# A change to a kernel

A Trainium2 kernel in raw Bass. Each change is traced through the code before it is run; then its result is given, and at the end why.

## The inputs

From the reference program:

~~~python
kernel_name = 'mk_xattn_ffn_d2_seqx_r8_e70cd4'
~~~

The reference program's inputs, by name, type and shape:

~~~text
x: float32 [8, 128, 128]
ctx_1024: float32 [8, 128, 128]
mask_BxSxS2_ik1: int32 [8, 128, 128]
mask_1x1xSxS2_ik1: int32 [1, 1, 128, 128]
L0_xattn_Wq: float32 [128, 128]
L0_xattn_Wk: float32 [128, 128]
L0_xattn_Wv: float32 [128, 128]
L0_xattn_Wo: float32 [128, 128]
L0_ffn_w_gate: float32 [512, 128]
L0_ffn_w_up: float32 [512, 128]
L0_ffn_w_down: float32 [128, 512]
L1_xattn_Wq: float32 [8, 8]
L1_xattn_Wk: float32 [8, 8]
L1_xattn_Wv: float32 [8, 8]
L1_xattn_Wo: float32 [128, 128]
L1_xattn_bo: float32 [128]
L1_ffn_W1: float32 [8, 256, 128]
L1_ffn_b1: float32 [8, 256]
L1_ffn_W2: float32 [8, 128, 256]
L1_ffn_b2: float32 [8, 128]
L1_ffn_Wg: float32 [8, 128]
L1_ffn_bg: float32 [8]
~~~

## The kernel

This version passes the check below. Parts that the changes do not touch are left out, as marked.

~~~python
from contextlib import ExitStack
import concourse.bass as bass
from concourse import mybir
F32 = mybir.dt.float32
BF16 = mybir.dt.bfloat16
I32 = mybir.dt.int32
ALU = mybir.AluOpType
ACT = mybir.ActivationFunctionType
AX = mybir.AxisListType
P = 128
NB = 8
H, DH = 16, 8
UNITS = 2 * NB
GROUPS = H // 2
# ... lines 15 to 17 left out
MROWS = ROWS + 6
INNER = 512
E, HID = 8, 256
ZCH = E * HID // P
MASKED = -(2.0 ** 100)
EPS = 1e-5
ROUND = 12582912.0
# ... lines 25 to 75 stand in the diff
        def sb(name, shape, dt=F32):
            return ctx.enter_context(nc.sbuf_tensor(name, shape, dt))
        def sem(name):
            return ctx.enter_context(nc.semaphore(name))
        banks = {k: [ctx.enter_context(nc.psum_tensor(f"ps_{k}{i}", [P, 512], F32))
                     for i in range(2 if k in "AB" else 1)] for k in "ABPQOX"}
        full = {k: sem(f"full_{k}") for k in banks}
        free = {k: sem(f"free_{k}") for k in banks}
        def psum(name, u, i=0):
            bank, n = where[name, u, i]
            return banks[bank][n % len(banks[bank])]
        def wait_free(eng, name, u, i=0):
            bank, n = where[name, u, i]
            if n + 1 > len(banks[bank]):
                eng.wait_ge(free[bank], n + 1 - len(banks[bank]))
        def wait_full(eng, name, u, i=0):
            bank, n = where[name, u, i]
            eng.wait_ge(full[bank], n + 1)
        def wait_done(eng, name, u, i=0):
            bank, n = where[name, u, i]
            eng.wait_ge(free[bank], n + 1)
# ... lines 97 to 112 left out
        wf_q = sb("wf_q", [P, 3, INNER], BF16)
        wf_t = sb("wf_t", [P, INNER])
# ... lines 115 to 117 left out
        wf_gu = sb("wf_gu", [P, 2])
        w1_sb = sb("w1_sb", [P, ZCH, P])
        w2_sb = sb("w2_sb", [P, ZCH, P])
# ... lines 121 to 132 stand in the diff
        st6 = sb("st6", [P, 4, 2, 6])
        mv = sb("mv", [P, 4, 2, 2])
        hv = sb("hv", [P, 4, 2, 1])
# ... lines 136 to 138 left out
        xT = sb("xT", [P, 2, P])
# ... lines 140 to 146 left out
        kblk = sb("kblk", [P, 2, GROUPS, 2, P], BF16)
# ... lines 148 to 153 left out
        attn = sb("attn", [P, 2, H, DH])
        aT_sb = sb("aT_sb", [P, 2, P])
        fs = sb("fs", [P, 2, 16])
        xr = sb("xr", [P, 2, P])
# ... lines 158 to 163 stand in the diff
        hq = sb("hq", [P, 2, INNER], BF16)
        hqT = sb("hqT", [P, 2, 4, P], BF16)
        mxT = sb("mxT", [P, 2, P])
        lg = sb("lg", [P, 2, 10, E])
        ls = sb("ls", [P, 2, 12])
        comb = sb("comb", [P, 2, E])
        hid = sb("hid", [P, 2, ZCH, P])
        yc = sb("yc", [P, E, P])
        ysum = sb("ysum", [P, 2, P])
        out_sb = sb("out_sb", [P, 2, P])
        s_cst, s_x, s_ctx, s_w0, s_mask, s_w1, s_wf, s_moe = [
            sem(n) for n in ("cst_in", "x_in", "ctx_in", "w0_in", "mask_in", "w1_in", "wf_in", "moe_in")]
        const_ready = sem("const_ready")
        mask_ready = sem("mask_ready")
        wsum_ready, wmean_ready, wq_ready = sem("wsum_ready"), sem("wmean_ready"), sem("wq_ready")
        b2_ready = sem("b2_ready")
        stats_ready = [sem(f"stats_ready{k}") for k in range(4)]
        rstd_ready = [sem(f"rstd_ready{k}") for k in range(4)]
        xh_ready = [sem(f"xh_ready{k}") for k in range(4)]
# ... lines 183 to 189 stand in the diff
        def ln(kind, u):
            return {"attn": 2 * (u // NB), "ffn": 1, "moe": 3}[kind], u % NB
        block = ctx.enter_context(nc.Block())
        @block.sync
        def _(sp):
            sp.dma_start(x_sb[:, 0, :], x[0]).then_inc(s_x, 16)
            sp.dma_start(cst_sb[:, :], cst).then_inc(s_cst, 16)
            sp.dma_start(ctx_sb[:, :, :], ctxT).then_inc(s_ctx, 16)
            sp.dma_start(wq_sb[0][:, :], w0q).then_inc(s_w0, 16)
            sp.dma_start(wkv_sb[0][:, :], w0kv).then_inc(s_w0, 16)
            sp.dma_start(x_sb[:, 1:NB, :], x[1:NB].rearrange("b t d -> t b d")).then_inc(s_x, 16)
            sp.dma_start(m0_i[:, :, :], mask0.rearrange("b q k -> q b k")).then_inc(s_mask, 16)
            sp.dma_start(m0T_i[:, :, :], mask0T).then_inc(s_mask, 16)
            sp.dma_start(m1_i[:, :], mask1).then_inc(s_mask, 16)
            sp.dma_start(m1T_i[:, :], mask1T).then_inc(s_mask, 16)
            sp.dma_start(wo_sb[0][:, :], w0o).then_inc(s_w0, 16)
            sp.dma_start(wf_sb[:, 0, :], wg).then_inc(s_wf, 16)
            sp.dma_start(wf_sb[:, 1, :], wu).then_inc(s_wf, 16)
            sp.dma_start(wf_sb[:, 2, :], wd).then_inc(s_wf, 16)
            for dst, src in ((wq_sb[1], w1q), (wkv_sb[1], w1kv), (wo_sb[1], w1o),
                             (bo_sb, bo.partition_broadcast(P))):
                sp.dma_start(dst[:, :], src).then_inc(s_w1, 16)
# ... lines 212 to 218 stand in the diff
                sp.wait_ge(out_ready, b + 1)
                sp.dma_start(out[b], out_sb[:, b % 2, :]).then_inc(s_out[b % 2], 16)
            for half in s_out:
                sp.wait_ge(half, 8 * NB)
        @block.gpsimd
        def _(pool):
            done = [0]
            def chain(ins):
                done[0] += 1
                ins.then_inc(pool_done, 1)
                pool.wait_ge(pool_done, done[0])
# ... lines 230 to 239 stand in the diff
                pool.tensor_scalar(dst, src, 0.0, MASKED, ALU.is_equal, ALU.mult).then_inc(mask_ready, 1)
            def rstd(kind, u):
                k, b = ln(kind, u)
                i = b % 2
                h, y, t = hv[:, k, i, 0:1], ry[:, k, i, :], rt[:, k, i, :]
                pool.wait_ge(stats_ready[k], b + 1)
                chain(pool.tensor_scalar(h, mv[:, k, i, 1:2], EPS, 0.5, ALU.add, ALU.mult))
                chain(pool.tensor_scalar(y[:, 0:1].bitcast(I32), h.bitcast(I32), -0.5, MAGIC, ALU.mult, ALU.add))
                for s in range(3):
                    chain(pool.tensor_scalar(t[:, s:s + 1], y[:, s:s + 1], y[:, s:s + 1], h, ALU.mult, ALU.mult))
                    last = pool.tensor_scalar(y[:, s + 1:s + 2], t[:, s:s + 1], 1.5, y[:, s:s + 1], ALU.subtract, ALU.mult)
# ... lines 251 to 266 stand in the diff
        @block.tensor
        def _(pe):
            def filled(mm, name, u, i=0):
                mm.then_inc(full[where[name, u, i][0]], 1)
            def maxima_scores(n, i):
                l, b = n // NB, n % NB
                o = psum("max", n, i)
                if i == 0:
                    wait_done(pe, "qs", n)
# ... lines 276 to 286 left out
            def shifted_scores(n, i):
                l, b = n // NB, n % NB
                o = psum("exp", n, i)
                if i == 0:
                    wait_done(pe, "qb", n)
                wait_free(pe, "exp", n, i)
# ... lines 293 to 304 left out
            def qkv(n):
# ... lines 306 to 311 left out
                wait_free(pe, "qkv", n)
                o = psum("qkv", n)
                pe.matmul(o[:, P:3 * P], ctx_sb[:, b, :], wkv_sb[l][:, :], start=True, stop=True)
                wait_done(pe, "xT", n)
# ... lines 316 to 322 left out
            def weighted_values(n):
                wait_free(pe, "pv", n)
                pe.wait_ge(v_ready, n + 1)
                wait_done(pe, "exp", n, 3)
# ... lines 327 to 332 left out
            def turn_outputs(n):
                wait_free(pe, "oT", n)
                wait_done(pe, "pv", n)
                o = psum("oT", n)
                for g in range(4):
                    mm = pe.transpose(o[:, g * P:(g + 1) * P], oT_sb[:, n % 2, g * P:(g + 1) * P], ident)
                filled(mm, "oT", n)
            def project(n):
                wait_free(pe, "wo", n)
# ... lines 342 to 354 stand in the diff
                o = psum("hT", b)[:, 0:256].bitcast(BF16)
                for c in range(4):
                    mm = pe.transpose(o[:, c * P:(c + 1) * P], hq[:, b % 2, c * P:(c + 1) * P], id_b[:, :])
                filled(mm, "hT", b)
            def down(b):
                wait_free(pe, "down", b)
                wait_done(pe, "hT", b)
# ... lines 362 to 365 left out
            def logits(b):
                if b == 0:
                    pe.wait_ge(s_moe, 96)
                wait_free(pe, "logit", b)
                wait_done(pe, "mxT", b)
                filled(pe.matmul(psum("logit", b)[:, 0:E], mxT[:, b % 2, :], gT_sb[:, :], start=True, stop=True), "logit", b)
            def hidden(b, i):
                wait_free(pe, "z", b, i)
                for c in range(4):
                    mm = pe.matmul(psum("z", b, i)[:, c * P:(c + 1) * P], w1_sb[:, 4 * i + c, :], mxT[:, b % 2, :],
                                   start=True, stop=True)
                filled(mm, "z", b, i)
            def experts(b, i):
                if b == 0 and i == 0:
                    pe.wait_ge(b2_ready, 1)
# ... lines 381 to 388 stand in the diff
                    mm = pe.matmul(o[:, e * P:(e + 1) * P], hid[:, b % 2, c, :], w2_sb[:, c, :],
                                   start=False, stop=(c == 8 * i + 7))
# ... lines 391 to 397 stand in the diff
                    k, b = ln("attn", u)
                    pe.wait_ge(xh_ready[k], b + 1)
                    turn("xT", u, xh[:, k, b % 2, :], ident)
                if name == "fxT":
                    pe.wait_ge(xq_ready, u + 1)
                    turn("fxT", u, xq[:, u % 2, :], id_b[:, :], BF16)
                if name == "mxT":
# ... lines 405 to 410 left out
                if name == "qs":
                    pe.wait_ge(qst_ready, u + 1)
                    stack("qs", u, qst[:, u % 3, :, :], ROWS)
                if name == "qb":
                    pe.wait_ge(mpart_ready, u + 1)
                    stack("qb", u, qst[:, u % 3, :, :], MROWS)
                if name == "pv": weighted_values(u)
                if name == "oT": turn_outputs(u)
                if name == "aT":
# ... lines 420 to 426 stand in the diff
                if name == "z": hidden(u, i)
                if name == "y": experts(u, i)
                if name == "qkv" and u == 0:
                    pe.wait_ge(wsum_ready, 3)
                    pe.wait_ge(const_ready, 5)
                    pe.wait_ge(dve_done, 2)
                    pe.matmul(banks["X"][0][:, 0:3], ones[:, :], wf_sum[:, :], start=True, stop=True).then_inc(wmean_ready, 1)
        @block.scalar
        def _(act):
            def freed(ins, name, u, i=0):
                ins.then_inc(free[where[name, u, i][0]], 1)
# ... lines 438 to 441 left out
            def high_parts(n):
                wait_full(act, "qkv", n)
                o = psum("qkv", n)
                if n >= 3:
                    act.wait_ge(full["Q"], where["qb", n - 3, 0][1] + 1)
                if n >= 2:
                    act.wait_ge(full["Q"], where["ks", n - 2, 0][1] + 1)
                if n == 0:
                    act.wait_ge(const_ready, 5)
# ... lines 451 to 455 left out
                if n >= 5:
                    act.wait_ge(full["O"], where["pv", n - 5, 0][1] + 1)
                act.activation(v_sb[:, n % 5, :, 0:DH], o[:, 2 * P:3 * P].rearrange("p (h d) -> p h d", h=H),
                               ACT.Copy).then_inc(v_ready, 1)
            def exps(n, i):
                wait_full(act, "exp", n, i)
                if n >= 2 and i == 0:
                    act.wait_ge(full["O"], where["pv", n - 2, 0][1] + 1)
                ins = act.activation(probs[:, n % 2, 4 * i:4 * i + 4, :],
                                     psum("exp", n, i)[:, :].rearrange("p (h k) -> p h k", h=4),
                                     ACT.Exp, scale=ATTN_SCALE[n // NB])
                freed(ins, "exp", n, i)
            def relu(b, i):
                wait_full(act, "z", b, i)
                if b >= 2 and i == 0:
                    act.wait_ge(full["A"], where["y", b - 2, 1][1] + 1)
                for c in range(4):
# ... lines 473 to 479 stand in the diff
                        act.wait_ge(full["P"], where["qkv", u - 2, 0][1] + 1)
                    evacuate(xT[:, u % 2, :], "xT", u, psum("xT", u)[:, 0:P])
                if name == "fxT":
                    if u >= 2:
                        act.wait_ge(full["A"], where["up", u - 2, 0][1] + 1)
                    evacuate(xqT[:, u % 2, :], "fxT", u, psum("fxT", u)[:, 0:P // 2].bitcast(BF16))
                if name == "mxT":
                    if u >= 2:
                        act.wait_ge(full["B"], where["z", u - 2, 3][1] + 1)
                    evacuate(mxT[:, u % 2, :], "mxT", u, psum("mxT", u)[:, 0:P])
                if name == "qkv": high_parts(u)
                if name == "ks":
                    if u >= 5:
                        act.wait_ge(full["B"], where["exp", u - 5, 3][1] + 1)
                    evacuate(kT[0:MROWS, u % 5, :, :].rearrange("p g k -> p (g k)"), "ks", u,
                             psum("ks", u)[0:MROWS, :].bitcast(BF16))
                if name == "pv":
                    if u >= 2:
                        act.wait_ge(full["O"], where["oT", u - 2, 0][1] + 1)
                    if u == 0:
                        act.wait_ge(const_ready, 5)
                    evacuate(oT_sb[:, u % 2, :], "pv", u, psum("pv", u)[:, :])
                if name == "aT":
# ... lines 503 to 521 stand in the diff
        def _(dve):
            done = [0]
            def mark(ins):
# ... lines 525 to 527 left out
            def chain(ins):
                dve.wait_ge(dve_done, mark(ins))
            def freed(ins, name, u, i=0):
# ... lines 531 to 536 stand in the diff
                dve.bn_aggr(mv[:, k, b % 2, :], st6[:, k, b % 2, :]).then_inc(stats_ready[k], 1)
            def normalise(kind, u):
                k, b = ln(kind, u)
                dve.wait_ge(rstd_ready[k], b + 1)
                if b >= 2:
                    if k in (0, 2):
                        dve.wait_ge(full["P"], where["xT", u - 2, 0][1] + 1)
                    if k == 3:
                        dve.wait_ge(full["P"], where["mxT", u - 2, 0][1] + 1)
                ins = dve.tensor_scalar(xh[:, k, b % 2, :], x_sb[:, b, :], mv[:, k, b % 2, 0:1], ry[:, k, b % 2, 3:4],
                                        ALU.subtract, ALU.mult)
                ins.then_inc(xh_ready[k], 1)
            def low_parts(n):
# ... lines 550 to 555 left out
                ins = dve.tensor_tensor(grp(kr[:, i, :]), grp(o[:, P:2 * P]), kk[:, :, PAIR:2 * PAIR], ALU.subtract)
                freed(ins, "qkv", n)
                wait_done(dve, "qkv", n)
# ... lines 559 to 562 left out
                dve.tensor_tensor(st[:, :, 2 * PAIR:3 * PAIR], grp(qr[:, i, :]), st[:, :, 0:PAIR],
                                  ALU.subtract).then_inc(qst_ready, 1)
                dve.tensor_tensor(kk[:, :, 5 * PAIR:6 * PAIR], grp(kr[:, i, :]), kk[:, :, 0:PAIR],
                                  ALU.subtract).then_inc(kst_ready, 1)
            def key_blocks(n):
                wait_done(dve, "ks", n)
                if n >= 2:
                    dve.wait_ge(full["A"], where["max", n - 2, 3][1] + 1)
                for j in range(2):
                    ins = dve.tensor_scalar(kblk[0:ROWS, n % 2, :, j, :], kT[0:ROWS, n % 5, :, :],
                                            cst_sb[0:ROWS, C_SEL + j:C_SEL + j + 1], None, ALU.mult)
                ins.then_inc(kblk_ready, 1)
            def query_blocks(n):
                wait_full(dve, "qb", n)
                if n >= 2:
                    dve.wait_ge(full["B"], where["exp", n - 2, 3][1] + 1)
                src = psum("qb", n)[0:MROWS, :].bitcast(BF16).rearrange("p (g k) -> p g k", g=GROUPS)
                for j in range(2):
                    ins = dve.tensor_scalar(qblk[0:MROWS, n % 2, :, j, :], src,
                                            cst_sb[0:MROWS, C_SEL + j:C_SEL + j + 1], None, ALU.mult)
                freed(ins, "qb", n)
            def query_stack(n):
                wait_full(dve, "qs", n)
                if n >= 2:
                    dve.wait_ge(full["A"], where["max", n - 2, 3][1] + 1)
                ins = dve.tensor_copy(qT[0:ROWS, n % 2, :, :].rearrange("p g k -> p (g k)"),
                                      psum("qs", n)[0:ROWS, :].bitcast(BF16))
                freed(ins, "qs", n)
            def maxima(n, i):
                wait_full(dve, "max", n, i)
                ins = dve.tensor_reduce(mx[:, n % 2, 4 * i:4 * i + 4],
# ... lines 594 to 599 stand in the diff
                m = [hd(nm[:, i, c, :]) for c in range(3)]
                chain(dve.tensor_scalar(nm[:, i, 0, :], mx[:, i, :], -1.0, None, ALU.mult))
                chain(dve.tensor_copy(st[:, :, :, 0], m[0]))
                chain(dve.tensor_tensor(m[1], m[0], st[:, :, :, 0], ALU.subtract))
                chain(dve.tensor_copy(st[:, :, :, 1], m[1]))
                dve.tensor_tensor(st[:, :, :, 2], m[1], st[:, :, :, 1], ALU.subtract).then_inc(mpart_ready, 1)
            def divide(n):
                wait_full(dve, "oT", n)
                o = psum("oT", n)[:, :].rearrange("p (h r) -> p h r", h=H)
                i = n % 2
                chain(dve.reciprocal(rden[:, i, :].unsqueeze(2), o[:, :, DH:DH + 1]))
                if n >= 2:
                    dve.wait_ge(full["O"], where["aT", n - 2, 0][1] + 1)
                ins = dve.tensor_tensor(attn[:, i, :, :], o[:, :, 0:DH],
                                        rden[:, i, :].unsqueeze(2).broadcast_to([P, H, DH]), ALU.mult)
                freed(ins, "oT", n)
            def add_attention(n):
                b = n % NB
                wait_full(dve, "wo", n)
                if n >= NB:
                    dve.wait_ge(xb_ready, b + 1)
                res = x_sb[:, b, :] if n < NB else xb_sb[:, b, :]
                ins = dve.tensor_tensor(x_sb[:, b, :], psum("wo", n)[:, 0:P], res, ALU.add)
                freed(ins, "wo", n)
                wait_done(dve, "wo", n)
            def quantise_x(b):
# ... lines 626 to 632 left out
                dve.tensor_scalar(f(4), f(1), wf_gu[:, 0:1], None, ALU.mult).then_inc(c_ready, 1)
                dve.tensor_scalar(f(5), f(1), f(1), wf_gu[:, 1:2], ALU.mult, ALU.mult)
                chain(dve.reciprocal(f(2), f(1)))
                chain(dve.tensor_scalar(f(3), f(2), QMAX, None, ALU.mult))
                chain(dve.tensor_scalar(xr[:, i, :], xh[:, 1, i, :], f(3), ROUND, ALU.mult, ALU.add))
# ... lines 638 to 650 stand in the diff
                i = b % 2
                f = lambda c: fs[:, i, c:c + 1]
                wait_done(dve, "up", b)
                chain(dve.tensor_reduce(f(7), z2[:, i, :], AX.X, ALU.max, apply_absolute_value=True))
                chain(dve.tensor_scalar(f(8), f(7), f(5), EPS, ALU.mult, ALU.max))
                dve.tensor_scalar(f(13), f(8), wf_mean[:, 2:3], 1.0 / QMAX, ALU.mult, ALU.mult)
                chain(dve.reciprocal(f(10), f(8)))
                chain(dve.tensor_scalar(f(11), f(10), QMAX, f(5), ALU.mult, ALU.mult))
                chain(dve.tensor_scalar(hr[:, :], z2[:, i, :], f(11), ROUND, ALU.mult, ALU.add))
                if b >= 2:
                    dve.wait_ge(full["X"], where["hT", b - 2, 0][1] + 1)
                dve.tensor_scalar(hq[:, i, :], hr[:, :], ROUND, QMAX, ALU.subtract, ALU.min).then_inc(hq_ready, 1)
            def add_ffn(b):
                wait_full(dve, "down", b)
                ins = dve.scalar_tensor_tensor(out=x_sb[:, b, :], in0=psum("down", b)[:, 0:P], scalar=fs[:, b % 2, 13:14],
                                               in1=x_sb[:, b, :], op0=ALU.mult, op1=ALU.add)
                freed(ins, "down", b)
                wait_done(dve, "down", b)
            def top2(b):
# ... lines 670 to 672 left out
                wait_full(dve, "logit", b)
                if b == 0:
                    dve.wait_ge(s_moe, 96)
                ins = dve.tensor_tensor(L(0), psum("logit", b)[:, 0:E], gb_sb[:, :], ALU.add)
                freed(ins, "logit", b)
                wait_done(dve, "logit", b)
# ... lines 679 to 688 left out
                dve.tensor_scalar(s(4), s(2), s(0), None, ALU.subtract).then_inc(d_ready, 1)
            def combine(b):
                i = b % 2
                L = lambda c: lg[:, i, c, :]
                s = lambda c: ls[:, i, c:c + 1]
                dve.wait_ge(e_ready, b + 1)
                chain(dve.tensor_scalar(s(6), s(5), 1.0, None, ALU.add))
                chain(dve.reciprocal(s(7), s(6)))
                chain(dve.tensor_scalar(s(8), s(5), s(7), None, ALU.mult))
                chain(dve.tensor_scalar(L(8), L(2), s(7), None, ALU.mult))
                chain(dve.scalar_tensor_tensor(out=comb[:, i, :], in0=L(5), scalar=s(8), in1=L(8),
                                               op0=ALU.mult, op1=ALU.add))
            def weigh(b, i):
                wait_full(dve, "y", b, i)
                ins = dve.tensor_tensor(yc[:, 4 * i:4 * i + 4, :], psum("y", b, i)[:, :].rearrange("p (e o) -> p e o", e=4),
                                        comb[:, b % 2, 4 * i:4 * i + 4].unsqueeze(2).broadcast_to([P, 4, P]), ALU.mult)
                freed(ins, "y", b, i)
                if i == 0:
                    return
                wait_done(dve, "y", b, i)
                chain(dve.tensor_reduce(ysum[:, b % 2, :], yc[:, :, :].rearrange("p e o -> p o e"), AX.X, ALU.add))
                if b >= 2:
                    dve.wait_ge(s_out[b % 2], 16 * (b // 2))
                dve.tensor_tensor(out_sb[:, b % 2, :], ysum[:, b % 2, :], x_sb[:, b, :], ALU.add).then_inc(out_ready, 1)
            def ternary_weights():
                dve.wait_ge(wmean_ready, 1)
                chain(dve.tensor_scalar(wf_mean[:, :], banks["X"][0][:, 0:3], 1.0 / (P * INNER), EPS, ALU.mult, ALU.max))
                chain(dve.reciprocal(wf_inv[:, :], wf_mean[:, :]))
                dve.tensor_scalar(wf_gu[:, 0:1], wf_mean[:, 0:1], 0.5 / QMAX, None, ALU.mult)
                chain(dve.tensor_scalar(wf_gu[:, 1:2], wf_mean[:, 0:1], wf_mean[:, 1:2], 0.5 / QMAX / QMAX, ALU.mult, ALU.mult))
                for k in range(3):
                    if k:
                        dve.wait_ge(wq_ready, k)
                    chain(dve.tensor_scalar(wf_t[:, :], wf_sb[:, k, :], wf_inv[:, k:k + 1], ROUND, ALU.mult, ALU.add))
                    chain(dve.tensor_scalar(wf_t[:, :], wf_t[:, :], ROUND, 1.0, ALU.subtract, ALU.min))
                    dve.tensor_scalar(wf_q[:, k, :], wf_t[:, :], -1.0, None, ALU.max).then_inc(wq_ready, 1)
# ... lines 725 to 734 stand in the diff
            stats("attn", 0)
            dve.wait_ge(s_wf, 48)
            for k in range(3):
# ... lines 738 to 781 stand in the diff
    import numpy as np
    import concourse.bacc as bacc
    from concourse.bass_utils import run_bass_kernel_spmd
    a = {k: np.asarray(v) for k, v in inputs.items()}
# ... lines 786 to 790 left out
    cst = np.zeros((P, C_N), np.float32)
    cst[:, C_ID:C_ID + P] = np.eye(P)
# ... lines 793 to 798 stand in the diff
        "mask0": a["mask_BxSxS2_ik1"],
        "mask0T": a["mask_BxSxS2_ik1"].transpose(2, 0, 1),
# ... lines 801 to 810 left out
        "wu": a["L0_ffn_w_up"].T,
        "wd": a["L0_ffn_w_down"].T.reshape(INNER // P, P, P).transpose(1, 0, 2).reshape(P, INNER),
# ... lines 813 to 819 stand in the diff
    }
    nc = bacc.Bacc("TRN2", target_bir_lowering=False, num_devices=1)
    arrays, args = {}, []
    for name in _ORDER:
        v = np.ascontiguousarray(data[name])
        arrays[f"in_{name}"] = v
        args.append(nc.dram_tensor(f"in_{name}", v.shape, mybir.dt.from_np(v.dtype), kind="ExternalInput").ap())
    args.append(nc.dram_tensor("out_y", (NB, P, P), F32, kind="ExternalOutput").ap())
# ... lines 828 to 830 left out
~~~

## The check

Each version is built for the chip and then run in the instruction-level simulator with its race detector on. The run must end, and the outputs must be finite and agree with the reference within bounds. A version can fail by a data race, a semaphore race, a deadlock, NaN or inf, wrong values, a read of memory that it has not written, or a refusal by the build. The simulator fills memory that was never written with NaN and refuses most reads of bytes that still belong to an earlier tile.

## Change 1, to the kernel above

~~~diff
--- before.py
+++ after.py
@@ -25,51 +25,43 @@
 MAGIC = -554214945.0
 QMAX = 127.0
 ATTN_SCALE = (DH ** -0.5, P ** -0.5)
-SLOTS = UNITS + 6
-C_ID, C_SEL, C_W8 = 0, P, P + 2
-C_N = P + 2 + E
-def timeline():
-    order = []
-    for t in range(SLOTS):
-        p, a, q, s, o = t, t - 1, t - 2, t - 3, t - 4
-        f1, f2, m1, m2 = t - 5, t - 6, t - 13, t - 14
-        ok = lambda u: 0 <= u < UNITS
-        okb = lambda u: 0 <= u < NB
-        for beat in range(4):
-            if ok(a): order.append(("A", "max", a, beat))
-            if ok(s): order.append(("B", "exp", s, beat))
-            if beat == 0:
-                if ok(p): order.append(("P", "xT", p, 0))
-                if ok(o): order.append(("O", "pv", o, 0))
-                if okb(m1): order.append(("P", "mxT", m1, 0))
-                if okb(f1): order.append(("P", "fxT", f1, 0))
-                if okb(m2): order.append(("A", "y", m2, 0))
-            if beat == 1:
-                if ok(p): order.append(("P", "qkv", p, 0))
-                if ok(q): order.append(("Q", "qb", q, 0))
-                if ok(o): order.append(("O", "oT", o, 0))
-                if okb(f2): order.append(("X", "hT", f2, 0))
-                if okb(m1): order.append(("X", "logit", m1, 0))
-                if okb(m1): order.append(("B", "z", m1, 0))
-                if okb(m2): order.append(("A", "y", m2, 1))
-            if beat == 2:
-                if ok(o): order.append(("O", "aT", o, 0))
-                if ok(p): order.append(("Q", "ks", p, 0))
-                if okb(f1): order.append(("A", "gate", f1, 0))
-                if okb(f1): order.append(("A", "up", f1, 0))
-                if okb(m1): order.append(("B", "z", m1, 1))
-            if beat == 3:
-                if ok(p): order.append(("Q", "qs", p, 0))
-                if ok(o): order.append(("O", "wo", o, 0))
-                if okb(f2): order.append(("X", "down", f2, 0))
-                if okb(m1): order.append(("B", "z", m1, 2))
-                if okb(m1): order.append(("B", "z", m1, 3))
-    return order
+BANK = {"max": "A", "gate": "B", "up": "A", "y": "A", "exp": "B", "z": "B", "xT": "P", "qkv": "P", "fxT": "P",
+        "mxT": "P", "qb": "Q", "ks": "Q", "qs": "Q", "pv": "O", "oT": "O", "aT": "O", "wo": "O",
+        "hT": "X", "down": "X", "logit": "X"}
+PER_BATCH = ("fxT", "gate", "up", "hT", "down", "mxT", "logit", "z", "y")
+C_ID, C_SEL, C_W8, C_R12, C_R2 = 0, P, P + 2, P + 2 + E, P + 3 + E
+C_N = P + 4 + E
+START = (13.0, 20.0)
+PE_AT = (
+    {"xT": 0, "qkv": 2, "ks": 7, "qs": 8, "max": (12, 13.2, 14.4, 15.6), "qb": 20, "exp": (23, 24.2, 25.4, 26.6),
+     "pv": 31, "oT": 33, "aT": 35, "wo": 37, "fxT": 45, "gate": 46.5, "up": 48, "hT": 53, "down": 55},
+    {"xT": 0, "qkv": 2, "ks": 7, "qs": 8, "max": (12, 13.2, 14.4, 15.6), "qb": 20, "exp": (23, 24.2, 25.4, 26.6),
+     "pv": 31, "oT": 33, "aT": 35, "wo": 37, "mxT": 43, "logit": 45, "z": (46, 47.5, 49, 50.5), "y": (52, 54)},
+)
+DVE_LAG, ACT_LAG = 0.5, 0.5
+DVE_AT = (
+    {"stats": -8, "norm": -4, "kblk": 8.5, "parts": 17, "fstats": 38, "fnorm": 42, "qx": 42.5, "z1": 48.2,
+     "qh": 50},
+    {"stats": -44, "norm": -4, "kblk": 8.5, "parts": 17, "fstats": 38, "fnorm": 42, "top": 46, "comb": 48},
+)
+ACT_AT = ({}, {"e": 47})
+def timeline(at, lag=0.0, extra=None):
+    steps = []
+    for n in range(UNITS):
+        layer = n // NB
+        start = n * START[0] if layer == 0 else NB * START[0] + (n - NB) * START[1]
+        for name, when in at[layer].items():
+            for i, w in enumerate(when if isinstance(when, tuple) else (when,)):
+                steps.append((start + w + lag, name, n, i))
+        for name, when in (extra[layer] if extra else {}).items():
+            steps.append((start + when, name, n, 0))
+    return [s[1:] for s in sorted(steps)]
 def build(nc, x, ctxT, mask0, mask0T, mask1, mask1T, w0q, w0kv, w0o, w1q, w1kv, w1o, bo,
           wg, wu, wd, m1T, mb1, m2T, mb2, gT, gb, cst, out):
-    order = timeline()
     count, where = {}, {}
-    for bank, name, u, i in order:
+    for name, n, i in timeline(PE_AT):
+        bank = BANK[name]
+        u = n % NB if name in PER_BATCH else n
         where[name, u, i] = (bank, count.get(bank, 0))
         count[bank] = count.get(bank, 0) + 1
     with ExitStack() as ctx:
@@ -121,12 +113,13 @@
         b1_sb = sb("b1_sb", [P, ZCH])
         b2_sb = sb("b2_sb", [P, E * P])
         b2_f = sb("b2_f", [P, E * P])
-        b2_p = sb("b2_p", [P, 3, E * P], BF16)
+        b2_h = sb("b2_h", [P, E * P], BF16)
+        b2_p = sb("b2_p", [P, E * P], BF16)
         gT_sb = sb("gT_sb", [P, E])
         gb_sb = sb("gb_sb", [P, E])
         cst_sb = sb("cst_sb", [P, C_N])
         id_b = sb("id_b", [P, P], BF16)
-        row0 = sb("row0", [P, P], BF16)
+        rows3 = sb("rows3", [P, P], BF16)
         ones = sb("ones", [P, P])
         ident = cst_sb[:, C_ID:C_ID + P]
         w8 = cst_sb[:, C_W8:C_W8 + E]
@@ -158,6 +151,7 @@
         xq = sb("xq", [P, 2, P], BF16)
         xqT = sb("xqT", [P, 2, P], BF16)
         th = sb("th", [P, INNER])
+        gate_sb = sb("gate_sb", [P, INNER])
         z1 = sb("z1", [P, INNER])
         z2 = sb("z2", [P, 2, INNER])
         hr = sb("hr", [P, INNER])
@@ -183,7 +177,7 @@
         xb_ready = sem("xb_ready")
         v_ready, qst_ready, kst_ready, kblk_ready, mpart_ready = [
             sem(n) for n in ("v_ready", "qst_ready", "kst_ready", "kblk_ready", "mpart_ready")]
-        c_ready, xq_ready, th_ready, hq_ready = [sem(n) for n in ("c_ready", "xq_ready", "th_ready", "hq_ready")]
+        c_ready, xq_ready, z1_ready, hq_ready = [sem(n) for n in ("c_ready", "xq_ready", "z1_ready", "hq_ready")]
         d_ready, e_ready, out_ready = sem("d_ready"), sem("e_ready"), sem("out_ready")
         s_out = [sem("out_stored0"), sem("out_stored1")]
         dve_done, pool_done, act_done = sem("dve_done"), sem("pool_done"), sem("act_done")
@@ -212,7 +206,7 @@
             sp.dma_start(w1_sb[:, :, :], m1T).then_inc(s_moe, 16)
             sp.dma_start(w2_sb[:, :, :], m2T).then_inc(s_moe, 16)
             sp.dma_start(b1_sb[:, :], mb1).then_inc(s_moe, 16)
-            sp.dma_start(b2_sb[0:1, :], mb2).then_inc(s_moe, 16)
+            sp.dma_start(b2_sb[0:3, :], mb2.partition_broadcast(3)).then_inc(s_moe, 16)
             sp.dma_start(gT_sb[:, :], gT).then_inc(s_moe, 16)
             sp.dma_start(gb_sb[:, :], gb.partition_broadcast(P)).then_inc(s_moe, 16)
             for b in range(NB):
@@ -230,10 +224,10 @@
             pool.memset(ones[:, :], 1.0).then_inc(const_ready, 1)
             pool.memset(kst[:, :, :, ROWS:MROWS], 1.0).then_inc(const_ready, 1)
             pool.memset(v_sb[:, :, :, DH:DH + 1], 1.0).then_inc(const_ready, 1)
-            pool.memset(row0[:, :], 0.0)
-            pool.memset(b2_p[:, :, :], 0.0).then_inc(const_ready, 1)
+            pool.memset(rows3[:, :], 0.0)
+            pool.memset(b2_p[:, :], 0.0).then_inc(const_ready, 1)
             pool.wait_ge(const_ready, 4)
-            pool.memset(row0[0:1, :], 1.0).then_inc(const_ready, 1)
+            pool.memset(rows3[0:3, :], 1.0).then_inc(const_ready, 1)
             pool.wait_ge(s_mask, 64)
             for dst, src in ((m0_b, m0_i), (m0T_b, m0T_i), (m1_b, m1_i), (m1T_b, m1T_i)):
                 dst, src = (dst[:, :], src[:, :]) if len(dst.shape) == 2 else (dst[:, :, :], src[:, :, :])
@@ -251,16 +245,13 @@
                     if s < 2:
                         chain(last)
                 last.then_inc(rstd_ready[k], 1)
-            for t in range(-1, SLOTS):
-                if 0 <= t + 1 < NB:
-                    rstd("attn", t + 1)
-                if 0 <= t - 4 < NB:
-                    rstd("ffn", t - 4)
-                if 0 <= t - 12 < NB:
-                    rstd("moe", t - 12)
-                if 0 <= t - 6 < NB:
-                    rstd("attn", t - 6 + NB)
-                    b = t - 6
+            for name, n, _ in timeline(({}, {}), 0, DVE_AT):
+                b = n % NB
+                if name == "stats":
+                    rstd("attn", n)
+                if name == "fstats":
+                    rstd("ffn" if n < NB else "moe", b)
+                if name == "stats" and n >= NB:
                     if b == 0:
                         pool.wait_ge(s_w1, 64)
                     pool.tensor_tensor(xb_sb[:, b, :], x_sb[:, b, :], bo_sb[:, :], ALU.add).then_inc(xb_ready, 1)
@@ -342,13 +333,13 @@
                 wait_done(pe, "aT", n)
                 filled(pe.matmul(psum("wo", n)[:, 0:P], aT_sb[:, n % 2, :], wo_sb[n // NB][:, :],
                                  start=True, stop=True), "wo", n)
-            def gate_up(b):
+            def gate_up(name, b):
                 if b == 0:
                     pe.wait_ge(wq_ready, 3)
                 wait_done(pe, "fxT", b)
-                for k, name in enumerate(("gate", "up")):
-                    wait_free(pe, name, b)
-                    filled(pe.matmul(psum(name, b)[:, :], xqT[:, b % 2, :], wf_q[:, k, :], start=True, stop=True), name, b)
+                wait_free(pe, name, b)
+                k = ("gate", "up").index(name)
+                filled(pe.matmul(psum(name, b)[:, :], xqT[:, b % 2, :], wf_q[:, k, :], start=True, stop=True), name, b)
             def turn_hidden(b):
                 wait_free(pe, "hT", b)
                 pe.wait_ge(hq_ready, b + 1)
@@ -381,8 +372,7 @@
                     pe.wait_ge(const_ready, 5)
                 wait_free(pe, "y", b, i)
                 o = psum("y", b, i)
-                for part in range(3):
-                    pe.matmul(o[:, :], row0[:, :], b2_p[:, part, i * 512:(i + 1) * 512], start=(part == 0), stop=False)
+                pe.matmul(o[:, :], rows3[:, :], b2_p[:, i * 512:(i + 1) * 512], start=True, stop=False)
                 wait_done(pe, "z", b, 2 * i + 1)
                 for c in range(8 * i, 8 * i + 8):
                     e = c // 2 - 4 * i
@@ -391,7 +381,8 @@
                 filled(mm, "y", b, i)
             pe.wait_ge(s_cst, 16)
             pe.wait_ge(dve_done, 1)
-            for bank, name, u, i in order:
+            for name, n, i in timeline(PE_AT):
+                u = n % NB if name in PER_BATCH else n
                 if name == "max": maxima_scores(u, i)
                 if name == "exp": shifted_scores(u, i)
                 if name == "xT":
@@ -420,7 +411,7 @@
                     wait_done(pe, "oT", u)
                     turn("aT", u, attn[:, u % 2, :, :].rearrange("p h d -> p (h d)"), ident)
                 if name == "wo": project(u)
-                if name == "gate": gate_up(u)
+                if name in ("gate", "up"): gate_up(name, u)
                 if name == "hT": turn_hidden(u)
                 if name == "down": down(u)
                 if name == "logit": logits(u)
@@ -473,7 +464,8 @@
                     ins = act.activation(hid[:, b % 2, 4 * i + c, :], psum("z", b, i)[:, c * P:(c + 1) * P],
                                          ACT.Relu, bias=b1_sb[:, 4 * i + c:4 * i + c + 1])
                 freed(ins, "z", b, i)
-            for bank, name, u, i in order:
+            for name, n, i in timeline(PE_AT, ACT_LAG, ACT_AT):
+                u = n % NB if name in PER_BATCH or name == "e" else n
                 if name == "exp": exps(u, i)
                 if name == "xT":
                     if u >= 2:
@@ -503,19 +495,20 @@
                     if u >= 2:
                         act.wait_ge(full["O"], where["wo", u - 2, 0][1] + 1)
                     evacuate(aT_sb[:, u % 2, :], "aT", u, psum("aT", u)[:, 0:P])
-                if name == "up":
+                if name == "gate":
                     wait_full(act, "gate", u)
                     act.wait_ge(c_ready, u + 1)
                     if u >= 1:
                         wait_done(act, "up", u - 1)
-                    act.activation(th[:, :], psum("gate", u)[:, :], ACT.Tanh, scale=fs[:, u % 2, 4:5]).then_inc(th_ready, 1)
+                    act.activation(th[:, :], psum("gate", u)[:, :], ACT.Tanh, scale=fs[:, u % 2, 4:5])
+                    freed(act.activation(gate_sb[:, :], psum("gate", u)[:, :], ACT.Copy), "gate", u)
                 if name == "hT":
                     if u >= 2:
                         act.wait_ge(full["X"], where["down", u - 2, 0][1] + 1)
                     evacuate(hqT[:, u % 2, :, :].rearrange("p c t -> p (c t)"), "hT", u,
                              psum("hT", u)[:, 0:256].bitcast(BF16))
                 if name == "z": relu(u, i)
-                if name == "logit":
+                if name == "e":
                     act.wait_ge(d_ready, u + 1)
                     act.activation(ls[:, u % 2, 5:6], ls[:, u % 2, 4:5], ACT.Exp).then_inc(e_ready, 1)
         @block.vector
@@ -531,6 +524,8 @@
                 ins.then_inc(free[where[name, u, i][0]], 1)
             def stats(kind, u):
                 k, b = ln(kind, u)
+                if k == 2:
+                    wait_done(dve, "down", b)
                 if u == 0 or (k == 0 and b == 1):
                     dve.wait_ge(s_x, 16 if b == 0 else 32)
                 chain(dve.bn_stats(st6[:, k, b % 2, :], x_sb[:, b, :]))
@@ -594,6 +589,7 @@
                                         psum("max", n, i)[:, :].rearrange("p (h k) -> p h k", h=4), AX.X, ALU.max)
                 freed(ins, "max", n, i)
             def maxima_parts(n):
+                wait_done(dve, "max", n, 3)
                 i = n % 2
                 st = qst[:, n % 3, :, ROWS:MROWS].rearrange("p g (j c) -> p g j c", j=2)
                 hd = lambda ap: ap.rearrange("p (g j) -> p g j", j=2)
@@ -638,13 +634,13 @@
                 if b >= 2:
                     dve.wait_ge(full["P"], where["fxT", b - 2, 0][1] + 1)
                 dve.tensor_scalar(xq[:, i, :], xr[:, i, :], ROUND, QMAX, ALU.subtract, ALU.min).then_inc(xq_ready, 1)
-            def gate_times_up(b):
-                dve.wait_ge(th_ready, b + 1)
-                ins = dve.scalar_tensor_tensor(out=z1[:, :], in0=th[:, :], scalar=1.0, in1=psum("gate", b)[:, :],
-                                               op0=ALU.add, op1=ALU.mult)
-                freed(ins, "gate", b)
+            def silu_gate(b):
                 wait_done(dve, "gate", b)
+                dve.scalar_tensor_tensor(out=z1[:, :], in0=th[:, :], scalar=1.0, in1=gate_sb[:, :],
+                                         op0=ALU.add, op1=ALU.mult).then_inc(z1_ready, 1)
+            def times_up(b):
                 wait_full(dve, "up", b)
+                dve.wait_ge(z1_ready, b + 1)
                 ins = dve.tensor_tensor(z2[:, b % 2, :], z1[:, :], psum("up", b)[:, :], ALU.mult)
                 freed(ins, "up", b)
             def quantise_h(b):
@@ -725,10 +721,12 @@
             def bias_parts():
                 dve.wait_ge(s_moe, 96)
                 dve.wait_ge(const_ready, 5)
-                chain(dve.tensor_copy(b2_p[0:1, 0, :], b2_sb[0:1, :]))
-                chain(dve.tensor_tensor(b2_f[0:1, :], b2_sb[0:1, :], b2_p[0:1, 0, :], ALU.subtract))
-                chain(dve.tensor_copy(b2_p[0:1, 1, :], b2_f[0:1, :]))
-                dve.tensor_tensor(b2_p[0:1, 2, :], b2_f[0:1, :], b2_p[0:1, 1, :], ALU.subtract).then_inc(b2_ready, 1)
+                r3 = lambda ap: ap[0:3, :]
+                for sel, src in ((C_R12, b2_sb), (C_R2, b2_f)):
+                    chain(dve.tensor_copy(r3(b2_h), r3(src)))
+                    chain(dve.scalar_tensor_tensor(out=r3(b2_f), in0=r3(b2_h), scalar=r3(cst_sb)[:, sel:sel + 1],
+                                                   in1=r3(src), op0=ALU.mult, op1=ALU.add))
+                dve.tensor_copy(r3(b2_p), r3(b2_f)).then_inc(b2_ready, 1)
             dve.wait_ge(s_cst, 16)
             mark(dve.tensor_copy(id_b[:, :], ident))
             mark(dve.memset(banks["O"][0][:, :], 0.0))
@@ -738,44 +736,33 @@
                 dve.tensor_reduce(wf_sum[:, k:k + 1], wf_sb[:, k, :], AX.X, ALU.add,
                                   apply_absolute_value=True).then_inc(wsum_ready, 1)
             normalise("attn", 0)
-            for bank, name, u, i in order:
-                if name == "max":
-                    maxima(u, i)
-                    if i == 3:
-                        wait_done(dve, "max", u, 3)
-                        maxima_parts(u)
-                if name == "xT" and u + 1 < NB:
-                    stats("attn", u + 1)
+            for name, n, i in timeline(PE_AT, DVE_LAG, DVE_AT):
+                b = n % NB
+                if name == "stats" and n: stats("attn", n)
+                if name == "norm" and n: normalise("attn", n)
                 if name == "qkv":
-                    low_parts(u)
-                    if u == 0:
+                    low_parts(n)
+                    if n == 0:
                         ternary_weights()
-                    if u == 1:
+                    if n == 1:
                         bias_parts()
-                    if u + 1 < NB:
-                        normalise("attn", u + 1)
-                if name == "ks": key_blocks(u)
-                if name == "qs": query_stack(u)
-                if name == "qb": query_blocks(u)
-                if name == "oT": divide(u)
-                if name == "wo":
-                    add_attention(u)
-                    kind = "ffn" if u < NB else "moe"
-                    stats(kind, u % NB)
-                    normalise(kind, u % NB)
-                    if u < NB:
-                        quantise_x(u)
-                if name == "up":
-                    gate_times_up(u)
-                    quantise_h(u)
-                if name == "down":
-                    add_ffn(u)
-                    stats("attn", NB + u)
-                    normalise("attn", NB + u)
-                if name == "logit":
-                    top2(u)
-                    combine(u)
-                if name == "y": weigh(u, i)
+                if name == "kblk": key_blocks(n)
+                if name == "qs": query_stack(n)
+                if name == "max": maxima(n, i)
+                if name == "parts": maxima_parts(n)
+                if name == "qb": query_blocks(n)
+                if name == "oT": divide(n)
+                if name == "wo": add_attention(n)
+                if name == "fstats": stats("ffn" if n < NB else "moe", b)
+                if name == "fnorm": normalise("ffn" if n < NB else "moe", b)
+                if name == "qx": quantise_x(b)
+                if name == "z1": silu_gate(b)
+                if name == "up": times_up(b)
+                if name == "qh": quantise_h(b)
+                if name == "down": add_ffn(b)
+                if name == "top": top2(b)
+                if name == "comb": combine(b)
+                if name == "y": weigh(b, i)
 _ORDER = ["x", "ctxT", "mask0", "mask0T", "mask1", "mask1T", "w0q", "w0kv", "w0o", "w1q", "w1kv", "w1o", "bo",
           "wg", "wu", "wd", "m1T", "mb1", "m2T", "mb2", "gT", "gb", "cst"]
 def kernel(**inputs):
@@ -793,6 +780,8 @@
     for r in range(MROWS):
         cst[r, C_SEL + ((r % PAIR) // DH if r < ROWS else (r - ROWS) // 3)] = 1.0
     cst[:, C_W8:C_W8 + E] = np.arange(E, 0, -1)
+    cst[1:3, C_R12] = -1.0
+    cst[2:3, C_R2] = -1.0
     data = {
         "x": a["x"],
         "ctxT": a["ctx_1024"].transpose(2, 0, 1),
@@ -813,7 +802,7 @@
         "m1T": a["L1_ffn_W1"].reshape(ZCH, P, P).transpose(2, 0, 1),
         "mb1": a["L1_ffn_b1"].reshape(ZCH, P).T,
         "m2T": a["L1_ffn_W2"].transpose(0, 2, 1).reshape(ZCH, P, P).transpose(1, 0, 2),
-        "mb2": a["L1_ffn_b2"].reshape(1, E * P),
+        "mb2": a["L1_ffn_b2"].reshape(E * P),
         "gT": a["L1_ffn_Wg"].T,
         "gb": a["L1_ffn_bg"],
         "cst": cst,
~~~

### Trace

1. Hunks in order.
 - Constants: `BANK`, `PER_BATCH`, two columns `C_R12`, `C_R2`; `timeline` now sorts events by time. `gate` moves from bank A to B.
 - Buffers: `b2_h` added, `b2_p` shrinks to one plane, `row0` becomes `rows3`, `gate_sb` added; `th_ready` becomes `z1_ready`.
 - SP: `b2_sb[0:3]` is loaded by a broadcast.
 - Pool: memsets for `rows3`/`b2_p`; the rstd loop follows `DVE_AT`.
 - PE: `gate_up` takes one name; one bias matmul; new loop.
 - ACT: new loop; `gate` does Tanh plus Copy; event `e`.
 - DVE: waits in `stats` and `maxima_parts`; `silu_gate`/`times_up`; `bias_parts`; new loop.
 - Host: columns of `cst`, `mb2` flat.

2. Constants: `C_SEL`=128..129, `C_W8`=130..137, `C_R12`=138, `C_R2`=139, `C_N`=140. No overlap. Space: `b2_p` drops 4 KiB per partition, `b2_h` adds 2 KiB and `gate_sb` 2 KiB; growth is 16 bytes or so.

3. Bias split. The six `s_moe` loads still total 96. Round one: `b2_h = bf16(b)`, `b2_f = b2_h*sel + b`, with sel 0 in row 0 and -1 in rows 1 and 2. Round two: sel is -1 in row 2 only, so `b2_f` holds b, r1, r2. The final copy rounds them to bf16. `rows3` has ones in rows 0..2, so one matmul sums the three parts, as before. Are the other rows written? `pool.memset(b2_p[:, :], 0.0)` and `memset(rows3[:, :], 0.0)` precede `const_ready` 5, on which both DVE and PE wait. The in-place `b2_f` step has equal addresses and `scalar_tensor_tensor` reads two tensors, so no two-port split applies. Each dependent step is chained.

4. Do the counts in `where` match the order of the frees? PE, ACT and DVE sort the same times with lags 0, 0.5, 0.5.
 Bank A (two buffers) is freed by DVE alone: max, up, y. Layer 1 tie: `y` i=0 at +52 and `max` of n+2 at 40+12=52. All are exact in floating point, so the name decides, max first, on PE and DVE alike. Then max1 53.2, y1 54, max2 54.4, max3 55.6.
 Bank B is freed by ACT alone: exp, gate, z; gate 46.5 and z 46..50.5 never equal exp times (36..39.6, 49..52.6 in layer 0; 43..46.6 in layer 1).
 Bank Q: `qb` n at 20 ties with `ks` n+1 at 13+7; the order is ks, qb on every engine. There is one buffer, so uses are serial. These counts agree.

5. Is a cycle possible?
 Layer 0: PE `qb` waits for ACT's `ks` at 20.5, which needs only PE events up to 20 that precede `qb`. DVE `parts` 17 precedes `qb`.
 Chain of the FFN: wo 37.5, fstats 38, rstd, fnorm 42, qx 42.5, PE fxT 45, ACT 45.5, gate 46.5, ACT gate 47, DVE z1 48.2, up 48.5, qh 50, hT 53, down 55, add 55.5. Every step moves forward.
 Boundary: n=7 `up` at 139 lies between max of n=9 i2 at 138.4 and i3 at 139.6; up needs i1 freed (137.7), i3 needs i2 (138.9).
 Bank P at n=8: xT of n=10 144, qkv 146, mxT 147; mxT needs `low_parts` at 146.5.
 Layer 1: top 46, ACT `e` 47, comb 48, y 52.5. No backward wait appears.

6. Pool loop. Its events are the `stats` and `fstats` subset in the DVE's own relative order, and it includes n=0, whose stats DVE issues before its loop. So `stats_ready[k]` is met in sequence. For n=8, stats at 60 follows `down` 0 at 55.5; n=15 is 200 against 146.5. `wait_done(dve, "down", b)` also fences the x_sb write.

7. Suspicion: layer-1 stats run 44 units ahead, spacing 20, while `mv[:, 2, b % 2]` has two slots. Norm of n=8 is at 104-4=100 and stats of n=10 is at 144-44=100. The tie goes to "norm" before "stats"; all these times are exact. n=9: norm 120, stats n=11 at 120, same. So the reader of slot 0 is issued first on the strictly FIFO DVE. Pool's overwrite of `ry` for b=2 waits for `stats_ready[2]` >= 3, incremented by a `bn_aggr` behind that normalise and a chained wait. Pool's read of the old `mv` finished before `rstd_ready`, on which normalise waited. Close, but the tie-break and the chained wait close it.

8. `xb_sb`: Pool reads `x_sb[:, b]` after stats; DVE overwrites it in `add_attention` only after `xb_ready >= b+1`. That holds.

9. Gate. ACT writes `th`, then `gate_sb`, and the Copy carries the free increment. Does DVE's `wait_done(dve, "gate", b)` cover `th`? ACT is strict FIFO by the Trainium skill's PSUM page, and `relu` uses the same shape: four writes, an increment on the last. For reuse at u, ACT waits for `up` u-1 done; that DVE product first waits `z1_ready >= b+1`, so `silu_gate` has read both buffers. z1 is rewritten in DVE order after `times_up`. The gate bank now has only ACT readers, both before the increment.

10. `gate_up` split: both names wait `fxT` done, and `xqT` reuse waits for `up` u-2, the later reader. `ternary_weights` has read bank X before `wq_ready` 3, which gate 0 awaits and which precedes hT. `fs` slot: `quantise_x(b+2)` at 68.5 follows `add_ffn(b)` at 55.5. `f(4)` is free once z1 of b waited for ACT.

11. Removed or moved waits. `maxima_parts` carries the `max` i=3 wait itself. mx slots: parts n at 17, max n+2 at 38.5. `add_attention` keeps its own wait before fstats. `comb` waits `e_ready`; `top` at 46 follows logit at 45. `weigh` for y follows comb on DVE, chained. Rings `qst % 3`, `kT % 5`, `probs % 2` keep explicit waits on PE counts that lie earlier in the new order.

12. Lines of `low_parts`, `top2` and part of `high_parts` are left out; the diff does not alter them.

13. Forecast: no fault emerges on the printed lines. The riskiest new access is the early `bn_aggr` into `mv[:, 2, 0]` for b=2, closed by the sort placing `norm` before `stats` at 100, by `dve.wait_ge(rstd_ready[k], b + 1)` for Pool's read and by the chained wait on `bn_stats` for the DVE's own read. A pass is expected, with leftover risk in the unseen lines.

Verdict before the run: it passes the check (chance of passing: 80 in 100).

### Result

The version passed the check.

## Why change 1 passed

A near version deadlocked:

~~~text
DeadlockException: Deadlock detected!
simulate(): machine quiescent with 26 timeline(s) still parked — deadlock:
  core 0 I-1751: parked on SemWait { wait: SyncWait { sync_type: semaphore, id: 106, ant_name: Some("free_A"), wait_mode: sem_ge_imm, wait_value: Some(53), wait_reg: None }, receive_overhead_ns: 29 }
  core 0 I-3196: parked on SemWait { wait: SyncWait { sync_type: semaphore, id: 104, ant_name: Some("full_O"), wait_mode: sem_ge_imm, wait_value: Some(35), wait_reg: None }, receive_overhead_ns: 8 }
[cut]
~~~

From that version to this one (the hunks that bear on the fault; 2 others are left out):

~~~diff
--- before.py
+++ after.py
@@ -26,5 +26,5 @@
 QMAX = 127.0
 ATTN_SCALE = (DH ** -0.5, P ** -0.5)
-BANK = {"max": "A", "gate": "A", "up": "A", "y": "A", "exp": "B", "z": "B", "xT": "P", "qkv": "P", "fxT": "P",
+BANK = {"max": "A", "gate": "B", "up": "A", "y": "A", "exp": "B", "z": "B", "xT": "P", "qkv": "P", "fxT": "P",
         "mxT": "P", "qb": "Q", "ks": "Q", "qs": "Q", "pv": "O", "oT": "O", "aT": "O", "wo": "O",
         "hT": "X", "down": "X", "logit": "X"}
@@ -35,5 +35,5 @@
 PE_AT = (
     {"xT": 0, "qkv": 2, "ks": 7, "qs": 8, "max": (12, 13.2, 14.4, 15.6), "qb": 20, "exp": (23, 24.2, 25.4, 26.6),
-     "pv": 31, "oT": 33, "aT": 35, "wo": 37, "fxT": 45, "gate": 46.5, "up": 46.6, "hT": 53, "down": 55},
+     "pv": 31, "oT": 33, "aT": 35, "wo": 37, "fxT": 45, "gate": 46.5, "up": 48, "hT": 53, "down": 55},
     {"xT": 0, "qkv": 2, "ks": 7, "qs": 8, "max": (12, 13.2, 14.4, 15.6), "qb": 20, "exp": (23, 24.2, 25.4, 26.6),
      "pv": 31, "oT": 33, "aT": 35, "wo": 37, "mxT": 43, "logit": 45, "z": (46, 47.5, 49, 50.5), "y": (52, 54)},
@@ -41,5 +41,5 @@
 DVE_LAG, ACT_LAG = 0.5, 0.5
 DVE_AT = (
-    {"stats": -8, "norm": -4, "kblk": 8.5, "parts": 17, "fstats": 38, "fnorm": 42, "qx": 42.5, "gtu": 48.5,
+    {"stats": -8, "norm": -4, "kblk": 8.5, "parts": 17, "fstats": 38, "fnorm": 42, "qx": 42.5, "z1": 48.2,
      "qh": 50},
     {"stats": -44, "norm": -4, "kblk": 8.5, "parts": 17, "fstats": 38, "fnorm": 42, "top": 46, "comb": 48},
@@ -495,10 +496,11 @@
                         act.wait_ge(full["O"], where["wo", u - 2, 0][1] + 1)
                     evacuate(aT_sb[:, u % 2, :], "aT", u, psum("aT", u)[:, 0:P])
-                if name == "up":
+                if name == "gate":
                     wait_full(act, "gate", u)
                     act.wait_ge(c_ready, u + 1)
                     if u >= 1:
                         wait_done(act, "up", u - 1)
-                    act.activation(th[:, :], psum("gate", u)[:, :], ACT.Tanh, scale=fs[:, u % 2, 4:5]).then_inc(th_ready, 1)
+                    act.activation(th[:, :], psum("gate", u)[:, :], ACT.Tanh, scale=fs[:, u % 2, 4:5])
+                    freed(act.activation(gate_sb[:, :], psum("gate", u)[:, :], ACT.Copy), "gate", u)
                 if name == "hT":
                     if u >= 2:
@@ -633,11 +635,11 @@
                     dve.wait_ge(full["P"], where["fxT", b - 2, 0][1] + 1)
                 dve.tensor_scalar(xq[:, i, :], xr[:, i, :], ROUND, QMAX, ALU.subtract, ALU.min).then_inc(xq_ready, 1)
-            def gate_times_up(b):
-                dve.wait_ge(th_ready, b + 1)
-                ins = dve.scalar_tensor_tensor(out=z1[:, :], in0=th[:, :], scalar=1.0, in1=psum("gate", b)[:, :],
-                                               op0=ALU.add, op1=ALU.mult)
-                freed(ins, "gate", b)
+            def silu_gate(b):
                 wait_done(dve, "gate", b)
+                dve.scalar_tensor_tensor(out=z1[:, :], in0=th[:, :], scalar=1.0, in1=gate_sb[:, :],
+                                         op0=ALU.add, op1=ALU.mult).then_inc(z1_ready, 1)
+            def times_up(b):
                 wait_full(dve, "up", b)
+                dve.wait_ge(z1_ready, b + 1)
                 ins = dve.tensor_tensor(z2[:, b % 2, :], z1[:, :], psum("up", b)[:, :], ALU.mult)
                 freed(ins, "up", b)
@@ -755,5 +757,6 @@
                 if name == "fnorm": normalise("ffn" if n < NB else "moe", b)
                 if name == "qx": quantise_x(b)
-                if name == "gtu": gate_times_up(b)
+                if name == "z1": silu_gate(b)
+                if name == "up": times_up(b)
                 if name == "qh": quantise_h(b)
                 if name == "down": add_ffn(b)
~~~

The place most likely to break is bank A, two buffers shared by `max`, `gate`, `up` and `y` in the near version. PE reuses by count (`eng.wait_ge(free[bank], n + 1 - len(banks[bank]))`), so DVE must free in PE's order.

At the layer boundary the near version did not. Unit 7 starts at 91 and unit 9 at 124. PE issued `gate` 7 at 137.5, `up` 7 at 137.6, then `max` 9 i=2 at 138.4. DVE sorted that `max` at 138.9, before `"gtu": 48.5` at 139.5. Ahead of it in bank A lie 36 + 2 maxima and 14 + 2 gate and up uses, so it has index 54 and waits for 54 + 1 - 2 = 53, the printed `free_A` value. Only 52 frees precede it. The 53rd is in `gate_times_up(7)`, queued on DVE behind `maxima(9, 2)`, which needs the blocked PE. That I-1751 is this PE wait is likely; the message does not name the matmul.

Now `"gate": "B"` is freed by ACT's Copy, and `up` is freed by DVE at its PE time plus `DVE_LAG`. PE has `max` 9 i=2 138.4, `up` 7 139, `max` 9 i=3 139.6; DVE has 138.9, 139.5, 140.1. `"z1": 48.2` (139.2) comes before DVE's `up`. The rule comes from the code; the semaphore and the value in the message agree with it.

The trace in hindsight. Steps 4 and 5 decided it. Step 4 compared free order per bank, and step 5 checked the very boundary, "`up` at 139 lies between max of n=9 i2 at 138.4 and i3 at 139.6". Its counts hold: `up` 7 has index 46 and waits for 45 frees, the 45th being i=1. Step 13 ranked the `mv` tie at 100 as riskiest; the near version's run points to bank A instead.

False: step 2, "growth is 16 bytes or so". `b2_p` drops 4096 bytes, `b2_h` and `gate_sb` add 2048 each, and `C_N` grows from 138 to 140, so growth is 8 bytes per partition.

Step 9's cover of `th` by the Copy's increment rests on ACT queue order; the simulator accepted it, a chip was not run. Step 12 names only some of the unseen lines.

To carry over. When engines order their work by separate time tables but share a counted ring of PSUM banks, compare the consumer's free order with the producer's use order, above all where the spacing changes between layers. A free given its own time instead of its producer's time plus the lag can fall behind a later use and deadlock.
